# A change to a kernel

A Trainium2 kernel in Tile. Each change is traced through the code before it is run; then its result is given, and at the end why.

## The inputs

From the reference program:

~~~python
kernel_name = 'mk_conv_preact_d2_conv_nhwc768_6fa7ff'
def setup_inputs(seed: int = 0):
    np.random.seed(seed)
    _w = jnp.asarray
    def _rec_inputs():
        import jax
        import jax.numpy as jnp
        _gk = jax.random.key(seed)
        x = -0.0005963 + 1.001 * jax.random.normal(jax.random.fold_in(_gk, 1), (4, 32, 32, 768), jnp.float32)
        return x
    x = _rec_inputs()
    def _L0_conv_setup():
        import jax, jax.numpy as jnp
        import numpy as np
        NUM_HEADS = 12
        def _get_rel_pos(size: int, rel_pos: jnp.ndarray) -> jnp.ndarray:
            coords = jnp.arange(size)[:, None] - jnp.arange(size)[None, :] + (size - 1)
            return rel_pos[coords]
        key = jax.random.key(seed)
        ks = jax.random.split(key, 6)
        C = 768
        hd = C // NUM_HEADS
        H = W = 32
        x = jax.random.normal(ks[0], (4, H, W, C), dtype=jnp.float32)
        Wqkv = jax.random.normal(ks[1], (C, 3 * C), dtype=jnp.float32) * 0.02
        Wproj = jax.random.normal(ks[2], (C, C), dtype=jnp.float32) * 0.02
        bproj = jax.random.normal(ks[3], (C,), dtype=jnp.float32) * 0.02
        rel_pos_h = jax.random.normal(ks[4], (2 * H - 1, hd), dtype=jnp.float32) * 0.02
        rel_pos_w = jax.random.normal(ks[5], (2 * W - 1, hd), dtype=jnp.float32) * 0.02
        return {'x': x, 'Wqkv': Wqkv, 'Wproj': Wproj, 'bproj': bproj, 'rel_pos_h': rel_pos_h, 'rel_pos_w': rel_pos_w}
    _L0_conv_all = _L0_conv_setup()
    _L0_conv_in = {k: v for k, v in _L0_conv_all.items() if k in ('Wqkv', 'Wproj', 'bproj', 'rel_pos_h', 'rel_pos_w', )}
    del _L0_conv_all
    def _L1_conv_setup():
        import jax, jax.numpy as jnp
        import numpy as np
        NUM_HEADS = 12
        def _rel_index(size):
            return jnp.arange(size)[:, None] - jnp.arange(size)[None, :] + (size - 1)
        key = jax.random.key(seed)
        ks = jax.random.split(key, 7)
        B, H, W, C = (192, 14, 14, 768)
        d = C // NUM_HEADS
        L = 2 * 14 - 1
        return {'x': jax.random.normal(ks[0], (B, H, W, C), dtype=jnp.float32), 'qkv_w': jax.random.normal(ks[1], (3 * C, C), dtype=jnp.float32) * 0.02, 'qkv_b': jax.random.normal(ks[2], (3 * C,), dtype=jnp.float32) * 0.02, 'proj_w': jax.random.normal(ks[3], (C, C), dtype=jnp.float32) * 0.02, 'proj_b': jax.random.normal(ks[4], (C,), dtype=jnp.float32) * 0.02, 'rel_pos_h': jax.random.normal(ks[5], (L, d), dtype=jnp.float32) * 0.02, 'rel_pos_w': jax.random.normal(ks[6], (L, d), dtype=jnp.float32) * 0.02}
    _L1_conv_all = _L1_conv_setup()
    _L1_conv_in = {k: v for k, v in _L1_conv_all.items() if k in ('qkv_w', 'qkv_b', 'proj_w', 'proj_b', 'rel_pos_h', 'rel_pos_w', )}
    del _L1_conv_all
    return {
        "x": x,
        "L0_conv_Wqkv": _L0_conv_in["Wqkv"],
        "L0_conv_Wproj": _L0_conv_in["Wproj"],
        "L0_conv_bproj": _L0_conv_in["bproj"],
        "L0_conv_rel_pos_h": _L0_conv_in["rel_pos_h"],
        "L0_conv_rel_pos_w": _L0_conv_in["rel_pos_w"],
        "L1_conv_qkv_w": _L1_conv_in["qkv_w"],
        "L1_conv_qkv_b": _L1_conv_in["qkv_b"],
        "L1_conv_proj_w": _L1_conv_in["proj_w"],
        "L1_conv_proj_b": _L1_conv_in["proj_b"],
        "L1_conv_rel_pos_h": _L1_conv_in["rel_pos_h"],
        "L1_conv_rel_pos_w": _L1_conv_in["rel_pos_w"],
    }
~~~

## The kernel

This version passes the check below.

~~~python
from contextlib import ExitStack
import concourse.bass as bass
import concourse.tile as tile
from concourse import mybir
from concourse._compat import with_exitstack
FP = mybir.dt.float32
AF = mybir.ActivationFunctionType
ALU = mybir.AluOpType
ENGINES = {getattr(mybir.EngineType, e) for e in ("PE", "DVE", "Activation", "Pool", "SP")}
P = 128
B, HW, C = 4, 32, 768
S = HW * HW
NH, D = 12, 64
NC = C // P
NT = S // P
NG, GS = 32, C // 32
EPS = 1e-5
SCALE = D ** -0.5
HALF = 512
LAYERS = 2
NP = NH // 2
FULL = 2 * HW - 1
BIG = 3.0e38
NB = NC // 2
WIDE = HW + 4
ROWS = (slice(0, D), slice(D, P))
UNITS = 35
@with_exitstack
def attention_blocks(ctx: ExitStack, tc: tile.TileContext, a: dict, out: bass.AP):
    nc = tc.nc
    PSUM = bass.MemoryType.PSUM
    const = ctx.enter_context(tc.tile_pool(name="const", bufs=1))
    wpool = ctx.enter_context(tc.tile_pool(name="weights", bufs=1))
    wopool = ctx.enter_context(tc.tile_pool(name="wo", bufs=4))
    upool = ctx.enter_context(tc.tile_pool(name="unit", bufs=UNITS))
    qkpool = ctx.enter_context(tc.tile_pool(name="qk", bufs=2))
    vpool = ctx.enter_context(tc.tile_pool(name="v", bufs=3))
    scpool = ctx.enter_context(tc.tile_pool(name="sc", bufs=6))
    tmppool = ctx.enter_context(tc.tile_pool(name="tmp", bufs=1))
    tbpool = ctx.enter_context(tc.tile_pool(name="tb", bufs=2))
    ptpool = ctx.enter_context(tc.tile_pool(name="pt", bufs=2))
    relpool = ctx.enter_context(tc.tile_pool(name="rel", bufs=3))
    spool = ctx.enter_context(tc.tile_pool(name="sums", bufs=NC // 2))
    small = ctx.enter_context(tc.tile_pool(name="small", bufs=4))
    dram = ctx.enter_context(tc.tile_pool(name="scratch", bufs=1, space=bass.MemoryType.DRAM))
    dram4 = ctx.enter_context(tc.tile_pool(name="scratch4", bufs=5, space=bass.MemoryType.DRAM))
    dram2 = ctx.enter_context(tc.tile_pool(name="scratch2", bufs=2, space=bass.MemoryType.DRAM))
    ps_s = ctx.enter_context(tc.tile_pool(name="ps_s", bufs=2, space=PSUM))
    ps_m = ctx.enter_context(tc.tile_pool(name="ps_m", bufs=2, space=PSUM))
    mid = [dram.tile([C, S], FP, tag=f"mid{b}", name=f"mid{b}") for b in range(B)]
    srcs = [[a["x"][b] for b in range(B)], mid]
    dsts = [mid, [out[b] for b in range(B)]]
    images = [(l, b) for l in range(LAYERS) for b in range(B)]
    NI = len(images)
    NPAIR = NI * NP
    def unit(name):
        return upool.tile([P, HALF], FP, tag="u", name=name)
    xn_of = {im: [[None] * NC, [None] * NC] for im in range(NI)}
    w_of, wv_of, wo_of = {}, {}, {}
    def chunk(rows, c):
        return rows.rearrange("(p c) s -> p c s", c=NC)[:, c, :]
    def load_x(im, c, h):
        l, b = images[im]
        xn_of[im][h][c] = unit(f"xn_{im}_{c}_{h}")
        load_half(xn_of[im][h][c], l, b, c, h)
    def load_half(to, l, b, c, h):
        nc.sync.dma_start(out=to, in_=chunk(srcs[l][b], c)[:, h * HALF : (h + 1) * HALF])
    def weights_of(g, name):
        if (g, name) not in w_of:
            n = NC if name in "ac" else NB
            w_of[g, name] = wpool.tile([P, n, P], FP, tag=f"w{name}", name=f"w{name}_{g}")
        return w_of[g, name]
    def load_w(g, name):
        im, pair = divmod(g, NP)
        src = a[f"wqk{images[im][0]}"][pair, "ac".index(name)]
        nc.sync.dma_start(out=weights_of(g, name), in_=src.rearrange("p (c o) -> p c o", c=NC))
    def load_wv(g):
        im, pair = divmod(g, NP)
        w = wpool.tile([P, NC, 2 * P], FP, tag="wv", name=f"wv_{g}")
        wv_of[g] = w, None
        nc.sync.dma_start(
            out=w, in_=a[f"wv{images[im][0]}"][pair // 2].rearrange("p (c o) -> p c o", c=NC)
        )
    def combine(g, stage):
        wa, wc, t1, t2, t4 = (weights_of(g, name) for name in "ac124")
        sub = lambda to, x, y: nc.gpsimd.tensor_tensor(to, x, y, ALU.subtract)
        if stage == 0:
            sub(t1, wc[:, :NB], wa[:, :NB])
            sub(wc[:, :NB], wc[:, NB:], wc[:, :NB])
        else:
            sub(t2, wc[:, NB:], t1)
            sub(t4, wa[:, NB:], t2)
    def combine_values(g, stage):
        w, t2 = wv_of[g]
        sub = lambda to, x, y: nc.gpsimd.tensor_tensor(to, x, y, ALU.subtract)
        w11, w21 = w[:, :NB, :P], w[:, NB:, :P]
        w12, w22 = w[:, :NB, P:], w[:, NB:, P:]
        if stage == 0:
            sub(w11, w12, w11)
            sub(w12, w22, w12)
        else:
            t2 = wpool.tile([P, NB, P], FP, tag="w2", name=f"wv2_{g}")
            wv_of[g] = w, t2
            sub(t2, w22, w11)
            sub(w21, w21, t2)
    same_group = ptpool.tile([P, 2, 4, NT, 2, HW], FP, tag="pt", name="same_group")
    same_group = same_group.rearrange("p n r k h i -> p (n r k h i)")[:, :P]
    nc.gpsimd.memset(same_group, 1.0)
    for sign, base in ((1, 0), (-1, GS // NC - 1)):
        nc.gpsimd.affine_select(
            out=same_group, in_=same_group, pattern=[[-sign * (GS // NC), NG], [0, GS // NC]],
            compare_op=ALU.is_ge, fill=0.0, base=base, channel_multiplier=sign,
        )
    tabs = []
    for l in range(LAYERS):
        tab = const.tile([P, 2, 2 * HW], FP, tag=f"tab{l}", name=f"tab{l}")
        nc.gpsimd.memset(tab, 0.0)
        for i, ax in enumerate("hw"):
            src = a[f"rel{ax}{l}"]
            n = src.shape[1]
            nc.scalar.dma_start(out=tab[:, i, FULL - n : FULL], in_=src)
            if n < FULL:
                nc.scalar.copy(
                    tab[:, i, : FULL - n],
                    tab[:, i, FULL - n : FULL - n + 1].to_broadcast([P, FULL - n]),
                )
        nc.scalar.mul(tab, tab, 1.0 / SCALE)
        tabs.append(tab.rearrange("p a r -> p (a r)"))
    for c in range(NC):
        for h in range(2):
            load_x(0, c, h)
    for name in "ac":
        load_w(0, name)
    load_wv(0)
    bo = []
    for l in range(LAYERS):
        t = const.tile([P, NC], FP, tag=f"bo{l}", name=f"bo{l}")
        nc.sync.dma_start(out=t, in_=a[f"bo{l}"])
        bo.append(t)
    bqkv = const.tile([P, 3, NP], FP, tag="bqkv", name="bqkv")
    nc.sync.dma_start(out=bqkv, in_=a["bqkv1"].rearrange("p (k n) -> p k n", k=3))
    means = const.tile([P, NI, 2], FP, tag="means", name="means")
    half_stats = {}
    def stats(im, c, i, x):
        if im not in half_stats:
            half_stats[im] = small.tile([P, 2 * NC, 6], FP, tag="st", bufs=2, name=f"st_{im}"), set()
        st, done = half_stats[im]
        nc.vector.bn_stats(st[:, 2 * c + i, :], x)
        done.add((c, i))
        if len(done) == 2 * NC:
            nc.vector.bn_aggr(means[:, im, :], st.rearrange("p n s -> p (n s)"))
    def norm_first():
        for c in range(NC):
            for i in range(2):
                stats(0, c, i, xn_of[0][i][c])
        mean, var = means[:, 0, 0:1], means[:, 0, 1:2]
        work = small.tile([P, NC + 2], FP, tag="nrm", bufs=2, name="nrm_0")
        off, part, inv, shift, root, mid = (work[:, k : k + 1] for k in range(6))
        total = ps_m.tile([P, 2, HALF], FP, tag="m", name="groups_0")[:, :, 0]
        spare = ps_m.tile([P, 2, HALF], FP, tag="m", name="spare_0")
        def busy(x):
            nc.tensor.matmul(spare[:, 0, : x.shape[-1]], lhsT=same_group, rhs=x, start=True, stop=True)
        for c in (NB, NB):
            busy(xn_of[0][1][c])
        nc.tensor.matmul(total[:, 0:1], lhsT=same_group, rhs=mean, start=True, stop=True)
        nc.vector.scalar_tensor_tensor(off, total[:, 0:1], -NC / GS, mean, ALU.mult, ALU.add)
        nc.vector.scalar_tensor_tensor(part, off, off, var, ALU.mult, ALU.add)
        for _ in range(2):
            busy(same_group)
        nc.tensor.matmul(total[:, 1:2], lhsT=same_group, rhs=part, start=True, stop=True)
        for _ in range(4):
            busy(same_group)
        nc.vector.tensor_scalar(mid, total[:, 0:1], NC / GS, None, ALU.mult)
        nc.vector.tensor_scalar(inv, total[:, 1:2], NC / GS, EPS, ALU.mult, ALU.add)
        nc.scalar.activation(root, inv, AF.Sqrt)
        nc.vector.reciprocal(inv, root)
        nc.vector.tensor_scalar(shift, mid, inv, -1.0, ALU.mult, ALU.mult)
        def apply(c, h, scalar):
            x = xn_of[0][h][c]
            if scalar:
                nc.scalar.activation(x, x, AF.Identity, bias=shift, scale=inv)
            else:
                nc.vector.tensor_scalar(x, x, inv, shift, ALU.mult, ALU.add)
        def exponential_table():
            nc.scalar.activation(root, shift, AF.Exp, scale=0.0)
        return apply, exponential_table
    turned = [const.tile([P, HW], FP, tag=f"turned{k}", name=f"turned{k}") for k in range(3)]
    for t in turned:
        nc.gpsimd.memset(t, 0.0)
    def norm(im):
        work = small.tile([P, NC + 2], FP, tag="nrm", bufs=2, name=f"nrm_{im}")
        inv, shift, var = (work[:, k : k + 1] for k in range(3))
        w0, w1, w2 = turned
        n = GS // NC
        by_group = lambda x: x.rearrange("p (g k) -> p g k", k=n)
        def spread(to, x):
            total = work[:, : HW // n]
            nc.vector.tensor_reduce(total, by_group(x), mybir.AxisListType.X, ALU.add)
            nc.vector.tensor_scalar(
                by_group(to), total.unsqueeze(2).to_broadcast([P, HW // n, n]), 1.0 / n, None, ALU.mult
            )
        def group_means():
            nc.vector.tensor_copy(w0[:, :2], means[:, im, :])
            nc.vector.transpose(w1, w0)
            spread(w0, w1)
        def squares():
            nc.gpsimd.tensor_tensor(w1, w1, w0, ALU.subtract)
            nc.gpsimd.tensor_tensor(w1, w1, w1, ALU.mult)
        def group_variances():
            spread(w1, w1)
            nc.vector.transpose(w2, w0)
            nc.vector.transpose(w0, w1)
            nc.vector.tensor_scalar(var, w2[:, 1:2], w0[:, 0:1], EPS, ALU.add, ALU.add)
            nc.scalar.activation(inv, var, AF.Sqrt)
        def inverses():
            nc.vector.reciprocal(inv, inv)
            nc.vector.tensor_scalar(shift, w2[:, 0:1], inv, -1.0, ALU.mult, ALU.mult)
        def apply(c, h):
            x = xn_of[im][h][c]
            nc.scalar.activation(x, x, AF.Identity, bias=shift, scale=inv)
        return {6: group_means, 7: group_variances, 0: inverses}, squares, apply
    sum_tiles = {}
    def sums(im, which, c, engine=nc.gpsimd):
        x0, x1 = xn_of[im]
        if which != 1:
            sum_tiles[im, which, c] = spool.tile(
                [P, HALF], FP, tag=f"s{which}", name=f"s{which}_{im}_{c}"
            )
        s = lambda k: sum_tiles[im, k, c]
        to, x, y = {
            1: lambda: (x1[c], x1[c], x1[c + NB]),
            2: lambda: (s(2), x1[c], x0[c]),
            3: lambda: (s(3), x0[c], x1[c]),
            4: lambda: (s(4), x0[c + NB], s(2)),
        }[which]()
        engine.tensor_tensor(to, x, y, ALU.add if which == 1 else ALU.subtract)
    qk_of, v_of, rel_of, t_of = {}, {}, {}, {}
    class Crossed:
        def __init__(self, make):
            self.make, self.parts = make, None
        def part(self):
            self.parts = self.parts or self.make()
            self.last = next(self.parts, None)
        def between(self, scalar=False):
            x = self.last[:, 0:1]
            if scalar:
                nc.scalar.copy(x, x)
                return
            nc.vector.tensor_reduce(x, x, mybir.AxisListType.X, ALU.max)
    def crossed(t, pairs, two, kept=1):
        n = len(pairs)
        for half in range(2):
            for at in range(n):
                at = n - 1 - at if half else at
                for h in range(2):
                    h = h ^ half
                    to, w, x = two(t, pairs[at], h, ROWS[h ^ half])
                    nc.tensor.matmul(
                        to, lhsT=w, rhs=x, start=at == half == 0, stop=at == 0 and half == 1
                    )
            if half == 0:
                yield two(t, pairs[n - 1], 1, slice(0, P))[kept]
    def products(g, kind):
        im, pair = divmod(g, NP)
        wa, wc, t1, t2, t4 = (weights_of(g, name) for name in "ac124")
        x0, x1 = xn_of[im]
        s2, s3, s4 = ([sum_tiles.get((im, k, c)) for c in range(NB)] for k in (2, 3, 4))
        bias = images[im][0] > 0
        if kind == 0:
            for which, tag in enumerate("qk"):
                qk_of[g, which] = qkpool.tile([P, S], FP, tag=tag, name=f"{tag}_{g}")
        q, k = qk_of[g, 0], qk_of[g, 1]
        t = ps_m.tile([P, 2, HALF], FP, tag="m", name=f"pj_{g}_{kind}")
        ops = {
            0: ((wa, x0), (wa[:, NB:], x0[NB:])),
            1: ((t2, s2), (wc, s3)),
            2: ((t1, x1), (t4, x1[NB:])),
            3: ((wc[:, NB:], s4),),
        }[kind]
        if kind == 3:
            w, x = ops[0]
            for c in range(NB):
                for h, rows in enumerate(ROWS):
                    nc.tensor.matmul(
                        t[:, h, :], lhsT=w[rows, c, :], rhs=x[c][rows, :],
                        start=(c == 0), stop=(c == NB - 1),
                    )
        else:
            yield from crossed(t, range(NB), lambda t, c, h, rows: (
                t[:, h, :], ops[h][0][rows, c, :], ops[h][1][c][rows, :]
            ))
        qs = [q[:, :HALF], q[:, HALF:]]
        ks = [k.rearrange("p (a m) -> p a m", a=4)[:, :, i * P : (i + 1) * P] for i in range(2)]
        ts = [t[:, h, :] for h in range(2)]
        turned = lambda x: x.rearrange("p (m a) -> p a m", a=4)
        kept = qs[1].rearrange("p (a m) -> p a m", a=4)
        def add(to, x, y, which=None):
            if which is None or not bias:
                nc.vector.tensor_tensor(to, x, y, ALU.add)
            else:
                nc.vector.scalar_tensor_tensor(
                    to, x, bqkv[:, which, pair : pair + 1], y, ALU.add, ALU.add
                )
        ts = [turned(x) for x in ts]
        if kind == 0:
            nc.scalar.copy(kept, ts[0])
            add(turned(qs[0]), ts[1], kept, 0)
            early_positions.append(lambda: positions(g, 0))
        elif kind == 1:
            add(ks[0], ts[0], kept)
            add(ks[1], ts[1], ks[0])
        elif kind == 2:
            add(turned(qs[1]), ts[1], ks[1], 0)
            add(ks[0], ts[0], ks[0])
            add(ks[1], ts[0], ks[1], 1)
        else:
            add(ks[0], ts[0], ks[0], 1)
            add(ks[0], ts[1], ks[0])
            if g + 1 < NPAIR:
                later.append(lambda: load_w(g + 1, "c"))
    def values(g, kind):
        im = g // NP
        w, w2 = wv_of[g]
        x0, x1 = xn_of[im]
        s2, s3, s4 = ([sum_tiles.get((im, k, c)) for c in range(NB)] for k in (2, 3, 4))
        if kind in (0, 3):
            v_of[g + kind // 3] = vpool.tile([P, NT, P], FP, tag="v", name=f"v_{g + kind // 3}")
        w11, w21 = w[:, :NB, :P], w[:, NB:, :P]
        w12, w22 = w[:, :NB, P:], w[:, NB:, P:]
        blocks = range(4)
        t = ps_m.tile([P, 2, 4, P], FP, tag="m", name=f"pv_{g}_{kind}")
        if kind == 3:
            for b in blocks:
                for c in range(NB):
                    for h, rows in enumerate(ROWS):
                        nc.tensor.matmul(
                            t[:, h, b, :], lhsT=s4[c][rows, b * P : (b + 1) * P], rhs=w22[rows, c, :],
                            start=(b, c) == (0, 0), stop=(b, c) == (3, NB - 1),
                        )
        else:
            ops = {
                0: ((w11, x0), (w21, x0[NB:])),
                1: ((w2, s2), (w12, s3)),
                2: ((w11, x1), (w21, x1[NB:])),
            }[kind]
            yield from crossed(t, [(b, c) for b in blocks for c in range(NB)], lambda t, bc, h, rows: (
                t[:, h, bc[0], :], ops[h][1][bc[1]][rows, bc[0] * P : (bc[0] + 1) * P],
                ops[h][0][rows, bc[1], :],
            ), 2)
        y00, y10 = v_of[g][:, :4], v_of[g][:, 4:]
        if kind:
            y01, y11 = v_of[g + 1][:, :4], v_of[g + 1][:, 4:]
        ts = [t[:, h] for h in range(2)]
        add = lambda to, x, y: nc.vector.tensor_tensor(to, x, y, ALU.add)
        if kind == 0:
            nc.scalar.copy(y10, ts[0])
            add(y00, ts[1], y10)
        elif kind == 3:
            add(y01, ts[0], y10)
            add(y01, ts[1], y01)
        elif kind == 1:
            add(y11, ts[0], y10)
            add(y01, ts[0], y01)
            add(y11, ts[1], y11)
        else:
            add(y10, ts[1], y11)
            add(y01, ts[0], y01)
            add(y11, ts[0], y11)
            if g + 2 < NPAIR:
                later.append(lambda: load_wv(g + 2))
    def positions(g, i):
        l = images[g // NP][0]
        q = qk_of[g, 0]
        if i == 0:
            t_of[g] = dram2.tile([2 * P, HALF], FP, tag="tdr", name=f"tdr_{g}")
        ps = ps_m.tile([P, 2, 4, P], FP, tag="m", name=f"tp_{g}_{i}")
        for j in range(4):
            for h in range(2):
                rows = slice(h * D, (h + 1) * D)
                at = 4 * i + j
                nc.tensor.matmul(
                    ps[:, h, j, :], lhsT=q[rows, at * P : (at + 1) * P], rhs=tabs[l][rows, :],
                    start=True, stop=True,
                )
        t = tmppool.tile([P, 2 * HW, 2, 4], FP, tag="tmp", name=f"t_{g}_{i}")
        nc.scalar.copy(t, ps[:, :, :, 2 * HW :].rearrange("p h j r -> p r h j"))
        raw = tmppool.tile([P, 2, 4, WIDE], FP, tag="raw", name=f"raw_{g}_{i}")
        first = ps[:, :, 0, 2 * HW - WIDE - 4 * 4 * i : 2 * HW - 4 * 4 * i]
        nc.scalar.copy(
            raw, bass.AP(first.tensor, first.offset, [first.ap[0], first.ap[1], [P - 4, 4], [1, WIDE]])
        )
        return lambda: place_positions(g, i, t, raw)
    def place_positions(g, i, t, raw):
        nc.scalar.dma_start(
            out=t_of[g][i * P : (i + 1) * P, :], in_=t.rearrange("p r h j -> p (r h j)")
        )
        both = relpool.tile([P, 2, 2, 4, HW], FP, tag="rel", name=f"rel_{g}_{i}")
        rel, turned = both[:, 0], both[:, 1].rearrange("p h j r -> p (h j r)")
        rel_of[g, i] = rel, turned
        for y in range(4):
            rows = slice(y * HW, (y + 1) * HW)
            nc.scalar.copy(rel[rows], raw[rows, :, :, WIDE - 1 - HW - y : WIDE - 1 - y])
        later.append(lambda: diagonals(g, i))
    def diagonals(g, i):
        td = t_of[g]
        for y in range(4):
            src = bass.AP(
                td.tensor, td.offset + (i * P + HW * y) * HALF + (HW - 1) * 8,
                [[HALF - 8, HW], [1, 8 * HW]],
            )
            (nc.scalar if y % 2 and not g + i else nc.sync).dma_start(
                out=rel_of[g, i][1][y * HW : (y + 1) * HW], in_=src
            )
    sc_of, st_of, tb_of, pt_of, attn_of = {}, {}, {}, {}, {}
    def biases(g, n):
        (rel, turned), m = rel_of[g, n // 4], n % 4
        turned = turned.rearrange("p (l a h j) -> p h j a l", a=4, h=2, j=4)
        for h in range(2):
            sc = scpool.tile([P, HW, HW], FP, tag="sc", name=f"sc_{g}_{n}_{h}")
            sc_of[g, n, h] = sc
            shape = [P, 4, HW, 8]
            nc.gpsimd.tensor_tensor(
                sc.rearrange("p (a k) (u l) -> p a (k u) l", a=4, l=8),
                rel[:, h, m, :].unsqueeze(1).unsqueeze(3).to_broadcast(shape),
                turned[:, h, m].unsqueeze(2).to_broadcast(shape),
                ALU.add,
            )
    def scores(g, n):
        q, k = qk_of[g, 0], qk_of[g, 1]
        ps = [ps_s.tile([P, S], FP, tag="s", name=f"s_{g}_{n}_{h}") for h in range(2)]
        for i in range(2):
            cols = slice(i * HALF, (i + 1) * HALF)
            for h in range(2):
                rows = slice(h * D, (h + 1) * D)
                nc.tensor.matmul(
                    ps[h][:, cols], lhsT=q[rows, n * P : (n + 1) * P], rhs=k[rows, cols],
                    start=True, stop=True,
                )
        return lambda: exponentials(g, n, ps)
    def exponentials(g, n, ps):
        scale = SCALE if g // NP < B else SCALE * SCALE
        st = small.tile([P, 3, 2], FP, tag="sm", name=f"sm_{g}_{n}")
        st_of[g, n] = st
        for h in range(2):
            sc = sc_of[g, n, h].rearrange("p k j -> p (k j)")
            nc.vector.tensor_tensor_reduce(
                out=sc, in0=ps[h], in1=sc, scale=-scale, scalar=BIG, op0=ALU.add, op1=ALU.min,
                accum_out=st[:, 0, h : h + 1],
            )
            nc.scalar.activation(
                sc, sc, AF.Exp, bias=st[:, 0, h : h + 1], scale=-1.0,
                accum_out=st[:, 1, h : h + 1],
            )
    def divide(g, n):
        st = st_of[g, n]
        last = g + 1 == NPAIR
        nc.vector.reciprocal(st[:, 2, :], st[:, 1, :])
        for h in range(2):
            sc = sc_of[g, n, h].rearrange("p k j -> p (k j)")
            if h == 0 and n in (2, 4) and not last:
                nc.gpsimd.tensor_scalar(sc, sc, st[:, 2, h : h + 1], 1.0, ALU.mult, ALU.mult)
            else:
                nc.scalar.mul(sc, sc, st[:, 2, h : h + 1])
    def turn(g, n):
        tb = tbpool.tile([P, HW, 2, HW], FP, tag="tb", name=f"tb_{g}_{n}")
        for h in range(2):
            nc.vector.transpose(tb[:, :, h, :], sc_of[g, n, h])
        td = dram4.tile([P, S * 2], FP, tag="td", name=f"td_{g}_{n}")
        nc.sync.dma_start(out=td, in_=tb.rearrange("p k h i -> p (k h i)"))
        behind[(2, 1, 1, 0)[n % 4]].append(lambda queue=None: read_back(g, n, td, queue))
    def read_back(g, n, td, queue=None):
        quarter, u = divmod(n, 2)
        if u == 0:
            pt_of[g, quarter] = ptpool.tile(
                [P, 2, 4, NT, 2, HW], FP, tag="pt", name=f"pt_{g}_{quarter}"
            )
        (queue or nc.sync).dma_start(
            out=pt_of[g, quarter][:, u].rearrange("p r k h i -> p r (k h i)"),
            in_=td.rearrange("(r j) (a t) -> (j a) r t", r=4, a=4),
        )
    def weigh(g, quarters):
        if quarters[0] % 2 == 0:
            attn_of.setdefault(g, []).append(unit(f"attn_{g}_{quarters[0] // 2}"))
        n = len(quarters)
        av = ps_m.tile([P, S], FP, tag="m", name=f"av_{g}_{quarters[0]}")[:, : n * 2 * P]
        for at, quarter in enumerate(quarters):
            for k in range(NT):
                for h in range(2):
                    rows = slice(h * D, (h + 1) * D)
                    nc.tensor.matmul(
                        av[rows, at * 2 * P : (at + 1) * 2 * P], lhsT=v_of[g][:, k, rows],
                        rhs=pt_of[g, quarter].rearrange("p n r k h i -> p (n r) k h i")[:, :, k, h, :],
                        start=(k == 0), stop=(k == NT - 1),
                    )
        at = quarters[0] % 2 * 2 * P
        to = attn_of[g][quarters[0] // 2][:, at : at + n * 2 * P]
        im, pair = divmod(g, NP)
        if images[im][0] == 0:
            nc.vector.tensor_copy(to, av)
        else:
            nc.vector.tensor_scalar(to, av, bqkv[:, 2, pair : pair + 1], None, ALU.add)
    CUTS = [0, NC // 2, NC - 1, NC]
    LAST = NI - 1
    tables = {}
    def combined(l, o, stage, held={}):
        if stage == 0:
            tables[l, o] = dram.tile([4, P, NB * P], FP, tag=f"tw{l}_{o}", name=f"tw_{l}_{o}")
            held[l, o] = [unit(f"t{k}_{l}_{o}")[:, : NB * P] for k in range(4)]
            for k, t in enumerate(held[l, o]):
                nc.sync.dma_start(
                    out=t, in_=a[f"wo{l}"][o + k % 2 * NB][:, k // 2 * NB * P : (k // 2 + 1) * NB * P]
                )
            return
        b11, b12, b21, b22 = held[l, o]
        sub = lambda to, x, y: nc.gpsimd.tensor_tensor(to, x, y, ALU.subtract)
        if stage == 1:
            sub(b11, b12, b11)
            sub(b12, b22, b12)
        elif stage == 2:
            sub(b22, b22, b11)
            sub(b21, b21, b22)
        else:
            for k, t in enumerate((b11, b22, b12, b21)):
                nc.sync.dma_start(out=tables[l, o][k], in_=t)
    order = [
        (im, kind, o) for im in range(LAST)
        for kind, o in ("a0", "a1", "a2", "b0", "b1", "b2", "c0", "c1", "d0", "c2", "d1", "d2")
    ]
    order = [(im, kind, int(o)) for im, kind, o in order]
    order_of = {group: at for at, group in enumerate(order)}
    out_weights = {}
    def fetch_out(at):
        if at >= len(order):
            if at < len(order) + 2:
                fetch(3 + 4 * (at - len(order)))
            return
        im, kind, o = order[at]
        l = images[im][0]
        raw = lambda k: a[f"wo{l}"][o + k % 2 * NB][:, k // 2 * NB * P : (k // 2 + 1) * NB * P]
        made = lambda k: tables[l, o][k - 1]
        out_weights[im, kind, o] = []
        for k, src in enumerate({
            "a": lambda: (raw(0), made(3)), "b": lambda: (raw(2), made(2)),
            "c": lambda: (made(1), made(4)), "d": lambda: (raw(3),),
        }[kind]()):
            w = wopool.tile([P, NB, P], FP, tag="wo", name=f"wo_{im}_{kind}{o}_{k}")
            nc.sync.dma_start(out=w, in_=src.rearrange("p (c o) -> p c o", o=P))
            out_weights[im, kind, o].append(w)
    s3_of, kept_x, kept_y = {}, {}, {}
    def out_sums(im, which, c):
        part = lambda k, i: attn_of[im * NP + k * NB + c][i]
        if which == 3:
            s3_of[im, c] = unit(f"os3_{im}_{c}")
        to, x, y, op = {
            3: lambda: (s3_of[im, c], part(0, 0), part(0, 1), ALU.subtract),
            1: lambda: (part(0, 1), part(0, 1), part(1, 1), ALU.add),
            2: lambda: (part(0, 0), part(0, 1), part(0, 0), ALU.subtract),
            4: lambda: (part(1, 0), part(1, 0), part(0, 0), ALU.subtract),
        }[which]()
        nc.gpsimd.tensor_tensor(to, x, y, op)
    def out_product(im, kind, o):
        l = images[im][0]
        ws = out_weights[im, kind, o]
        half = lambda p, i: [attn_of[im * NP + p * NB + c][i] for c in range(NB)]
        t = ps_m.tile([P, 2, HALF], FP, tag="m", name=f"o{kind}_{im}_{o}")
        if kind == "d":
            for c in range(NB):
                for h, rows in enumerate(ROWS):
                    nc.tensor.matmul(
                        t[:, h, :], lhsT=ws[0][rows, c, :], rhs=half(1, 0)[c][rows],
                        start=(c == 0), stop=(c == NB - 1),
                    )
        else:
            xs = {
                "a": lambda: (half(0, 0), [s3_of[im, c] for c in range(NB)]),
                "b": lambda: (half(1, 0), half(0, 0)),
                "c": lambda: (half(0, 1), half(1, 1)),
            }[kind]()
            yield from crossed(t, range(NB), lambda t, c, h, rows: (
                t[:, h, :], ws[h][rows, c, :], xs[h][c][rows]
            ))
        t0, t1 = t[:, 0, :], t[:, 1, :]
        add = lambda to, x, y: nc.vector.tensor_tensor(to, x, y, ALU.add)
        def with_bias(to, x, y, o):
            nc.vector.scalar_tensor_tensor(to, x, bo[l][:, o : o + 1], y, ALU.add, ALU.add)
        if kind == "a":
            kept_x[o], kept_y[o] = unit(f"ox_{im}_{o}"), unit(f"oy_{im}_{o}")
            nc.vector.tensor_copy(kept_x[o], t0)
            add(kept_y[o], t1, kept_x[o])
        elif kind == "b":
            x, y, r = kept_x[o], kept_y[o], unit(f"or_{im}_{o}_0")
            with_bias(r, t0, x, o)
            add(x, t1, x)
            add(y, t1, y)
            complete(im, o, 0, r, 4 if o == 2 else 1)
        elif kind == "c":
            x, y, r = kept_x[o], kept_y[o], unit(f"or_{im}_{o}_1")
            add(x, t0, x)
            with_bias(r, t1, y, o)
            with_bias(y, t0, y, o + NB)
            complete(im, o, 1, r, 14 if o == 2 else 1)
            complete(im, o + NB, 1, y, 14 if o == 2 else 2)
        else:
            x = kept_x[o]
            with_bias(x, t0, x, o + NB)
            add(x, t1, x)
            complete(im, o + NB, 0, x, (3, 6, 14)[o])
        at = order_of[im, kind, o]
        ahead_by = {"d0": (2, 3), "c2": (3,), "d1": (), "d2": (2,)}
        for k in ahead_by.get(f"{kind}{o}", (2,)):
            early.append(lambda k=k: fetch_out(at + k))
    def complete(im, o, i, r, delay):
        l, b = images[im]
        if im + 1 == LAST and delay > 4:
            delay = 2
        def load():
            res = unit(f"res_{im}_{o}_{i}")
            load_half(res, l, b, o, i)
            at_sums.setdefault(here[0] + 1, []).append(lambda: add(res))
        def add(res):
            nc.gpsimd.tensor_tensor(res, res, r, ALU.add)
            at_start.setdefault(here[0] + 1, []).append(lambda: store(res))
        def store(res):
            nc.sync.dma_start(out=chunk(dsts[l][b], o)[:, i * HALF : (i + 1) * HALF], in_=res)
            if l + 1 < LAYERS:
                at_stats.setdefault(here[0], []).append(lambda: stats(im + B, o, i, res))
        at_start.setdefault(here[0] + delay, []).append(load)
    at_start, at_sums, at_stats, here = {}, {}, {}, [0]
    parts = [(o, i) for o in range(NC) for i in range(2)]
    res_of, sum_of = {}, {}
    fetched = [0, 0]
    def fetch(upto):
        l, b = images[LAST]
        while fetched[0] <= min(upto, len(parts) - 1):
            o, i = parts[fetched[0]]
            if i == 0:
                w = wopool.tile([P, NB, P], FP, tag="wo", name=f"wo_{LAST}_{o}")
                nc.sync.dma_start(
                    out=w, in_=a[f"wo{l}"][o][:, : NB * P].rearrange("p (c o) -> p c o", o=P)
                )
                for c in range(NB):
                    wo_of[LAST, o, c] = w[:, c, :]
            res_of[o, i] = unit(f"res_{LAST}_{o}_{i}")
            load_half(res_of[o, i], l, b, o, i)
            fetched[0] += 1
    def fetch_last():
        l = images[NI - 1][0]
        src = a[f"wo{l}"].rearrange("o p (c k) -> c p o k", c=NC)
        for c in range(NC // 2, NC):
            if c + 1 < NC:
                w = weights_of(NPAIR, "ac"[c - NC // 2])
            else:
                w = wpool.tile([P, NC, 2 * P], FP, tag="wv", name=f"w_last_{c}")[:, :, :P]
            nc.sync.dma_start(out=w, in_=src[c])
            for o in range(NC):
                wo_of[NI - 1, o, c] = w[:, o, :]
    def project_out_two(o):
        t = ps_m.tile([P, 2, HALF], FP, tag="m", name=f"oo_{o}")
        yield from crossed(t, range(NB), lambda t, c, i, rows: (
            t[:, i, :], wo_of[LAST, o, c][rows], attn_of[LAST * NP + c][i][rows],
        ))
        for i in range(2):
            put_result(0, o, i, t[:, i, :])
    def project_out(p, o, i):
        c0, c1 = CUTS[p : p + 2]
        t = ps_m.tile([P, S], FP, tag="m", name=f"o_{p}_{o}_{i}")[:, :HALF]
        for c in range(c0, c1):
            nc.tensor.matmul(
                t, lhsT=wo_of[LAST, o, c], rhs=attn_of[LAST * NP + c][i],
                start=(c == c0), stop=(c == c1 - 1),
            )
            if c < c1 - 1:
                yield True
        put_result(p, o, i, t)
        yield True
    def put_result(p, o, i, t):
        l, b = images[LAST]
        if p == 0:
            sum_of[o, i] = to = res_of[o, i]
            nc.vector.scalar_tensor_tensor(to, t, bo[l][:, o : o + 1], to, ALU.add, ALU.add)
        else:
            to = sum_of[o, i]
            nc.vector.tensor_tensor(to, t, to, ALU.add)
        if p == 2:
            nc.sync.dma_start(out=chunk(dsts[l][b], o)[:, i * HALF : (i + 1) * HALF], in_=to)
        if p == 0 and i == 1:
            fetch(2 * o + 9)
    early, later, early_positions = [], [], []
    behind = [[], [], [], []]
    def run(todo):
        while todo:
            todo.pop(0)()
    def prepare(g):
        first, kinds = (g - 1, (1, 2)) if g % 2 else (g, (0, 3))
        groups = {f"G{kind}": Crossed(lambda kind=kind: products(g, kind)) for kind in range(4)}
        for k, kind in enumerate(kinds):
            groups[f"V{k}"] = Crossed(lambda kind=kind: values(first, kind))
        return groups
    out_plan = {
        0: ("b0", "b1", None), 1: ("b2", "c0", None), 2: ("c1", "", "d0"), 3: ("c2", "d1", "d2"),
        4: ("a0", "", ""), 5: ("a1", "a2", None),
    }
    def out_groups(g):
        im, pair = divmod(g, NP)
        plan = out_plan[pair]
        if im == LAST and pair >= 4:
            make = [lambda o=o: project_out_two(o) for o in range(2)] if pair == 4 else [None, None]
        else:
            at = im if pair >= 4 else im - 1
            if at < 0:
                return {}
            make = [
                (lambda name=name: out_product(at, name[0], int(name[1]))) if name else None
                for name in plan if name is not None
            ]
        groups = [make_one and Crossed(make_one) for make_one in make]
        if len(groups) == 2:
            groups.append(groups[1])
        return dict(zip(("O0", "O1", "O next"), groups))
    def put_out(p, groups):
        return [(project_out(p, at // 2, at % 2), CUTS[p + 1] - CUTS[p]) for at in groups]
    def take(groups, n):
        while groups and n > 0:
            group, count = groups[0]
            if next(group, None) is None:
                groups.pop(0)
            else:
                groups[0] = (group, count - 1)
                n -= 1
        while groups and groups[0][1] == 0:
            for _ in groups.pop(0)[0]:
                pass
    streams = [(0, n) for n in range(6)] + [(1, 3), (1, 4), (2, 4), (2, 5), (3, 2), (3, 3)]
    loads = {
        (3, 5): ((0, 0),), (3, 6): ((0, 3),), (4, 0): ((0, 1), (0, 4)), (4, 1): ((1, 0), (1, 1), (0, 2)),
        (4, 2): ((1, 3), (1, 4), (0, 5)), (4, 3): ((1, 2), (1, 5)),
    }
    streams = {at: divmod(k, 2) for k, at in enumerate(streams)}
    out_sum_steps = {
        (4, 1): (0, 3, 0), (4, 2): (0, 3, 1), (4, 3): (0, 3, 2), (5, 2): (0, 1, 0), (5, 4): (0, 1, 1),
        (0, 3): (1, 1, 2), (0, 1): (1, 2, 0), (0, 2): (1, 2, 1), (0, 4): (1, 2, 2),
    }
    combining = {}
    for k in range(LAYERS * NB):
        for stage in range(4):
            combining.setdefault(NT + 4 * k + stage + (stage > 0), []).append((k // NB, k % NB, stage))
    applies = {
        1: ((0, 0), (0, 3)), 2: ((0, 1), (0, 4)), 3: ((1, 0), (1, 1), (0, 2)),
        4: ((1, 3), (1, 4), (0, 5)), 5: ((1, 2), (1, 5)),
    }
    sum_steps = {
        (4, 4): ((3, 0), (3, 1)),
        (4, 5): ((1, 0), (2, 0), (4, 0)),
        (4, 6): ((1, 1), (2, 1), (4, 1)),
        (4, 7): ((3, 2), (1, 2)),
        (5, 0): ((2, 2),),
        (5, 1): ((4, 2),),
    }
    with tc.manual_schedule(engines=ENGINES):
        apply, exponential_table = norm_first()
        for stage in range(2):
            combine(0, stage)
        for h in range(2):
            for c in range(NB):
                apply(c, h, False)
                apply(c + NB, h, True)
        exponential_table()
        for c in range(NB):
            sums(0, 3, c, nc.vector)
        for which in (1, 4):
            for c in range(NB):
                if which == 4:
                    sums(0, 2, c, nc.vector)
                sums(0, which, c)
        now = prepare(0)
        def both(*names):
            for name in names:
                now[name].part()
            for name in names:
                now[name].between(scalar="G0" in names)
            for name in names:
                now[name].part()
        both("G0", "V0")
        placing = [early_positions.pop()()]
        run(placing)
        both("G1", "G2")
        later.pop(0)()
        for stage in range(2):
            combine_values(0, stage)
        load_w(1, "a")
        now["G3"].part()
        positions(0, 1)()
        run(later)
        run(later)
        ahead = prepare(1)
        biases(0, 0)
        scores(0, 0)()
        ahead["G0"].part()
        ahead["G0"].between()
        divide(0, 0)
        biases(0, 1)
        held = []
        same = {
            0: ("O1 previous", "G0", "V0"), 4: ("G1", "G3", "G2"), 5: ("G2", "O0"),
            7: ("O0", "O1", "G0 next"),
        }
        plans = {**same, 1: ("V0", "V1"), 3: ("V1", "G1")}, {**same, 1: ("V0",), 3: ("G1", "V1")}
        first_plan = {
            **same, 0: ("G0", "V3"), 1: ("V0",), 2: ("V0", "V1"), 3: ("V1", "G1"),
        }
        before = {"V3": now["V1"]}
        units = [(g, n) for g in range(NPAIR) for n in range(NT)]
        for at, (g, n) in enumerate(units):
            im, pair = divmod(g, NP)
            end = im == LAST
            here[0] = at
            if n == 0:
                now = dict(ahead) if g + 1 < NPAIR else {}
                ahead = prepare(g + 2) if g + 2 < NPAIR else {}
                if g + 1 < NPAIR:
                    now.update(out_groups(g))
                now["O1 previous"], now["V3"] = before.get("O next"), before.get("V3")
                now["G0 next"] = ahead.get("G0")
                before = now
                if pair == 3 and not end:
                    stages, squares, apply = norm(im + 1)
                todo = []
                if g + 1 == NPAIR:
                    fetch_last()
                    todo = put_out(0, range(4, 12)) + put_out(1, range(12))
                    todo += put_out(2, range(0, 12, 2))
            shares = [3, 6, 0, 6, 6, 6, 0, 6]
            if not end:
                for h, c in loads.get((pair, n), ()):
                    load_x(im + 1, c, h)
            if (pair, n) in streams and im + 1 < B:
                c, i = streams[pair, n]
                x = unit(f"stream_{im + 1}_{c}_{i}")
                load_half(x, 0, im + 1, c, i)
                at_stats.setdefault(at + 2, []).append(
                    lambda im=im, c=c, i=i, x=x: stats(im + 1, c, i, x)
                )
            for part in combining.get(at, []):
                if part[2] % 3 == 0:
                    combined(*part)
            if (pair, n) == (4, 0) and im == 0:
                fetch_out(0)
                fetch_out(1)
            if n == 3 and 0 < g + 1 < NPAIR - 1:
                later.append(lambda: load_w(g + 2, "a"))
            if n not in (2, 6) or at == 2:
                for group in held:
                    group.between()
                held = []
            run(at_start.pop(at, []))
            run(early)
            early, later = later, early
            if at + 2 < len(units):
                biases(*units[at + 2])
            if pair == 2 and n < NB and im:
                out_sums(im - 1, 4, n)
            exps = scores(*units[at + 1]) if at + 1 < len(units) else None
            if n == 7:
                placing = []
            if n == 7 and g + 1 < NPAIR:
                placing.append(positions(g + 1, 1))
            if exps:
                exps()
            if n in (2, 7):
                run(placing)
            run(behind[0])
            behind.append(behind.pop(0))
            if (pair, n) in ((3, 7), (4, 0)) and not end:
                stages[n]()
            pieces = [now[name] for name in (plans[pair % 2] if g else first_plan).get(n, ()) if now.get(name)]
            if n == 0 and len(pieces) == 2:
                pieces.insert(0, None)
            def run_part(k):
                if k < len(pieces) and pieces[k]:
                    group = pieces[k]
                    started = group.parts is not None
                    group.part()
                    if not started and group.last is not None:
                        held.append(group)
            run_part(0)
            turn(g, n)
            done = 2 if n == 0 else len(pieces) if n == 1 or (n, pair % 2) == (3, 0) else 1
            for k in range(1, done):
                run_part(k)
            if n == 1:
                placing = [positions_of() for positions_of in early_positions]
                early_positions.clear()
            if (n, pair % 2) == (3, 0):
                for group in held:
                    group.between(scalar=True)
                held = []
            if at + 1 < len(units):
                divide(*units[at + 1])
            if n in (0, 1) and g + 1 < NPAIR:
                combine(g + 1, n)
            if n in (3, 5) and pair % 2 and g + 1 < NPAIR:
                combine_values(g + 1, n // 4)
            if pair == 4 and not end:
                for h, c in applies.get(n, ()):
                    apply(c, h)
            if not end:
                for which, c in sum_steps.get((pair, n), ()):
                    sums(im + 1, which, c)
            if (pair, n) in out_sum_steps:
                back, which, c = out_sum_steps[pair, n]
                if 0 <= im - back < LAST:
                    out_sums(im - back, which, c)
            for part in combining.get(at, []):
                if part[2] % 3:
                    combined(*part)
            run(at_sums.pop(at, []))
            run(at_stats.pop(at, []))
            if (pair, n) == (3, 6) and not end:
                stages[n]()
                squares()
            if (n, pair % 2) == (3, 1):
                for group in held:
                    group.between()
                held = []
            for k in range(done, len(pieces)):
                run_part(k)
            take(todo, shares[n])
            if n == 6:
                weigh(g, (0, 1))
            elif n == 2 and g:
                weigh(g - 1, (2, 3))
        for reads in behind:
            for read in reads:
                read(nc.scalar)
        take(todo, 24)
        for quarter in (2, 3):
            weigh(NPAIR - 1, (quarter,))
        todo = put_out(2, range(1, 12, 2))
        take(todo, len(todo))
def kernel(
    x, L0_conv_Wqkv, L0_conv_Wproj, L0_conv_bproj, L0_conv_rel_pos_h, L0_conv_rel_pos_w,
    L1_conv_qkv_w, L1_conv_qkv_b, L1_conv_proj_w, L1_conv_proj_b, L1_conv_rel_pos_h,
    L1_conv_rel_pos_w,
):
    import concourse.bacc as bacc
    import numpy as np
    from concourse.bass_utils import run_bass_kernel_spmd
    def by_pair(w):
        w = w.reshape(P, NC, 3, NP, P)[:, :, :2]
        return w.transpose(3, 2, 0, 1, 4).reshape(NP, 2, P, NC * P)
    def by_two(w):
        w = w[:, 2 * C :].reshape(P, NC, NP // 2, 2 * P)
        return w.transpose(2, 0, 1, 3).reshape(NP // 2, P, NC * 2 * P)
    def by_output(w):
        return w.reshape(NC, P, P, NC).transpose(3, 1, 0, 2).reshape(NC, P, NC * P)
    def table(r):
        r = np.asarray(r)[::-1].T
        return np.concatenate([r, r], axis=0)
    arrays = {
        "x": np.asarray(x).reshape(B, S, C).transpose(0, 2, 1),
        "wqk0": by_pair(np.asarray(L0_conv_Wqkv)),
        "wqk1": by_pair(np.asarray(L1_conv_qkv_w).T),
        "wv0": by_two(np.asarray(L0_conv_Wqkv)),
        "wv1": by_two(np.asarray(L1_conv_qkv_w).T),
        "wo0": by_output(np.asarray(L0_conv_Wproj)),
        "wo1": by_output(np.asarray(L1_conv_proj_w).T),
        "bqkv1": np.asarray(L1_conv_qkv_b).reshape(3 * NP, P).T,
        "bo0": np.asarray(L0_conv_bproj).reshape(P, NC),
        "bo1": np.asarray(L1_conv_proj_b).reshape(P, NC),
        "relh0": table(L0_conv_rel_pos_h),
        "relw0": table(L0_conv_rel_pos_w),
        "relh1": table(L1_conv_rel_pos_h),
        "relw1": table(L1_conv_rel_pos_w),
    }
    arrays = {n: np.ascontiguousarray(v) for n, v in arrays.items()}
    nc = bacc.Bacc("TRN2", target_bir_lowering=False, num_devices=1, dynamic_dma_scratch_size=1024)
    aps = {n: nc.dram_tensor(f"in_{n}", v.shape, FP, kind="ExternalInput").ap() for n, v in arrays.items()}
    out = nc.dram_tensor("out", (B, C, S), FP, kind="ExternalOutput").ap()
    with tile.TileContext(nc) as tc:
        attention_blocks(tc, aps, out)
    r = run_bass_kernel_spmd(nc, [{f"in_{n}": v for n, v in arrays.items()}], core_ids=[0])
    got = r.results[0]["out"]
    return np.ascontiguousarray(got.transpose(0, 2, 1)).reshape(B, HW, HW, C)
~~~

## The check

Each version is built for the chip and then run in the instruction-level simulator with its race detector on. The run must end, and the outputs must be finite and agree with the reference within bounds. A version can fail by a data race, a semaphore race, a deadlock, NaN or inf, wrong values, a read of memory that it has not written, or a refusal by the build. The simulator fills memory that was never written with NaN and refuses most reads of bytes that still belong to an earlier tile. Tile gives a tile its slot at its first write; tiles of one tag take their slots in the order in which the code first writes them, while other ready work may be reordered; a deadlock over slots is found when the kernel is built.

## Change 1, to the kernel above

~~~diff
--- before.py
+++ after.py
@@ -453,14 +453,10 @@
             )
     def divide(g, n):
         st = st_of[g, n]
-        last = g + 1 == NPAIR
         nc.vector.reciprocal(st[:, 2, :], st[:, 1, :])
         for h in range(2):
             sc = sc_of[g, n, h].rearrange("p k j -> p (k j)")
-            if h == 0 and n in (2, 4) and not last:
-                nc.gpsimd.tensor_scalar(sc, sc, st[:, 2, h : h + 1], 1.0, ALU.mult, ALU.mult)
-            else:
-                nc.scalar.mul(sc, sc, st[:, 2, h : h + 1])
+            nc.scalar.mul(sc, sc, st[:, 2, h : h + 1])
     def turn(g, n):
         tb = tbpool.tile([P, HW, 2, HW], FP, tag="tb", name=f"tb_{g}_{n}")
         for h in range(2):
@@ -522,6 +518,23 @@
         else:
             for k, t in enumerate((b11, b22, b12, b21)):
                 nc.sync.dma_start(out=tables[l, o][k], in_=t)
+    def single(l, o, which):
+        if (l, o) not in tables:
+            tables[l, o] = dram.tile([4, P, NB * P], FP, tag=f"tw{l}_{o}", name=f"tw_{l}_{o}")
+        raw = lambda k: a[f"wo{l}"][o + k % 2 * NB][:, k // 2 * NB * P : (k // 2 + 1) * NB * P]
+        made = lambda k: tables[l, o][k - 1]
+        x, y = (unit(f"t{k}_{l}_{o}_{which}")[:, : NB * P] for k in range(2))
+        for to, at in zip((x, y), {
+            1: lambda: (raw(1), raw(0)), 2: lambda: (raw(3), made(1)),
+            4: lambda: (raw(2), made(2)), 3: lambda: (raw(3), raw(1)),
+        }[which]()):
+            nc.sync.dma_start(out=to, in_=at)
+        at_sums.setdefault(here[0] + 2, []).append(
+            lambda: nc.gpsimd.tensor_tensor(x, x, y, ALU.subtract)
+        )
+        at_start.setdefault(here[0] + 3, []).append(
+            lambda: nc.sync.dma_start(out=made(which), in_=x)
+        )
     order = [
         (im, kind, o) for im in range(LAST)
         for kind, o in ("a0", "a1", "a2", "b0", "b1", "b2", "c0", "c1", "d0", "c2", "d1", "d2")
@@ -741,9 +754,14 @@
         (0, 3): (1, 1, 2), (0, 1): (1, 2, 0), (0, 2): (1, 2, 1), (0, 4): (1, 2, 2),
     }
     combining = {}
-    for k in range(LAYERS * NB):
-        for stage in range(4):
-            combining.setdefault(NT + 4 * k + stage + (stage > 0), []).append((k // NB, k % NB, stage))
+    for k in range(NB):
+        for stage, after in enumerate((0, 2, 3, 4)):
+            combining.setdefault(NT + 2 + 10 * k + after, []).append((0, k, stage))
+    singles = [(0, 3), (1, 3), (2, 3), (0, 1), (0, 2), (0, 4), (1, 1), (1, 2), (2, 1), (2, 2), (1, 4), (2, 4)]
+    singles = {
+        ((3 + k // 6) * NP + p) * NT + n: made
+        for k, (made, (p, n)) in enumerate(zip(singles, 2 * [(0, 1), (0, 4), (1, 2), (2, 4), (3, 2), (4, 0)]))
+    }
     applies = {
         1: ((0, 0), (0, 3)), 2: ((0, 1), (0, 4)), 3: ((1, 0), (1, 1), (0, 2)),
         4: ((1, 3), (1, 4), (0, 5)), 5: ((1, 2), (1, 5)),
@@ -843,6 +861,9 @@
             for part in combining.get(at, []):
                 if part[2] % 3 == 0:
                     combined(*part)
+            if at in singles:
+                made = singles[at]
+                at_start.setdefault(at, []).append(lambda made=made: single(LAYERS - 1, *made))
             if (pair, n) == (4, 0) and im == 0:
                 fetch_out(0)
                 fetch_out(1)
~~~

### Trace

1. The diff, in order.
- `divide`: the gpsimd `tensor_scalar` branch goes. Every head uses `nc.scalar.mul` on the `sc` tile with `st[:, 2, h]`.
- New `single(l, o, which)`: two `unit` tiles (tag `u`, 35 slots), two sync loads, a gpsimd subtract at +2, a sync store to `tables[l, o][which - 1]` at +3.
- `combining`: layer 0 only, stages at 10+10k plus 0, 2, 3, 4.
- `singles`: twelve tables for layer 1, in images 3 and 4.
- Main loop: `single` is appended to `at_start[at]`.

2. `divide`. Is an order lost? `sc` is written by ScalarE's Exp, scaled, and read by `nc.vector.transpose` in `turn`. `st[:, 2, :]` comes from the DVE reciprocal. All are tile accesses, so Tile draws the waits, and the operands (SBUF, [P,1] scale) are those already used at h=1. Closed.

3. Formulas. The old code has b11=raw(0), b12=raw(1), b21=raw(2), b22=raw(3). It makes T1=b12-b11, T3=b22-b12, T2=b22-T1, T4=b21-T2 and stores (T1, T2, T3, T4) as `made(1..4)`. In `single`: 1 is raw(1)-raw(0), 2 is raw(3)-made(1), 4 is raw(2)-made(2), 3 is raw(3)-raw(1). The four agree. `x - y` uses the same 384 columns per tile.

4. Layer 0 timing. k=0: load at 10, subtract 12 and 13, store 14. k=1: 20 to 24. k=2: 30, 32, 33, 34. Readers: `fetch_out(0)` and `fetch_out(1)` run at at=32 (pair 4, n 0) and read `made(3)` of o=0 and o=1, stored at 14 and 24. `fetch_out(2)` is queued when `a0` ends at n=7 (at=39), after 34. `b` and `c` come later still. No unwritten DRAM is read.

5. Layer 1 timing. Image 3: (0,3) at pair 0 n1, (1,3) at 0/4, (2,3) at 1/2, (0,1) at 2/4, (0,2) at 3/2, (0,4) at 4/0. Image 4: (1,1) 0/1, (1,2) 0/4, (2,1) 1/2, (2,2) 2/4, (1,4) 3/2, (2,4) 4/0. The first reader is `a0` of image 4, fetched during image 4 by `ahead_by` from image 3's last groups, or 3/… at the earliest, after image 3's tables. `b1` needs (1,2) and is fetched in image 4's pair 5; `c2` needs (2,4), stored at 4/3, and is fetched in image 5. All stores precede.

6. Closest chain: (1,2) at 0/4 reads `made(1)`, whose store is set for 0/1+3 = 0/4. Which comes first? The store lambda was appended to `at_start[0/4]` during 0/1; `single` is appended on reaching 0/4. `run` pops from the front, so the store is written first. Two DMAs on one queue are not ordered (the Trainium skill, DMA page), but `tables` is a DRAM pool tile and Tile tracks write then read, adding the completion wait. Other chains (0,1)→(0,2)→(0,4), (2,1)→(2,2)→(2,4), (1,2)→(1,4) have at least a full pair between them.

7. Slots of tag `u`, the risky resource: does a sync DMA wait for a slot that only a later sync DMA frees? Layer 0 first, at=35: x1 halves 6, next x 12, attention 8, `os3` 3, plus 4 just stored, 33. Fits.

8. Image 3, pair 0. Streams are off (`im + 1 < B` false). At 0/1: x 12, previous attention 11, `kept_x`/`kept_y` 6, single 2: 31. At 0/4: 12+12+6, the old x, two new: 33. At 0/6 one attention more while a y goes: at most 33. At 1/1, the unchanged peak: 12+12+6+1 and two r/res pairs, 35.

9. 1/2 is the tight one. `b0` ended at 0/7: res loaded 1/0, added 1/1, stored and measured by `stats` at 1/2. `b1` ended at 1/0: loaded 1/1, added 1/2. When `single` runs: 12+12+6+1, res0, r1, res1 = 34. x takes slot 35; y must wait. It is freed by `stats` of res0 on DVE or by the gpsimd add reading r1, both written later in the iteration. Does either need a sync DMA behind y? gpsimd before the add: `biases` for n=4, whose `sc` slots were freed by `turn` at n=1 and whose diagonals were issued at n=0. res1 was loaded at 1/1, ahead of y. DVE before `stats`: exponentials of n=3, `turn(g, 2)`, whose `tb` slot is freed by n=0's DMA, issued earlier, and the reciprocal in `divide(g, 3)`, which waits for ScalarE's Exp. No product piece runs at n=2. So both releases proceed and y goes on; a delay, no cycle.

10. After it, `weigh(g - 1, (2, 3))` takes one more: 12+12+6+2+res1+2 = 35, once res0 and r1 are gone. Its `pt` reads were issued by 1/0. Closed.

11. 2/4: x 12, previous attention 9, kept 5, attention 4, one res being stored, `b2`'s r and res, 33, plus 2: 35. Fits. 3/2: 12+9+4+5+3 = 33, plus 2: 35; the attention tile then takes a slot freed by the `c1` add. 3/3: 12+9+4+6, res, x, y, then the `d0` residual: 35. 3/5: 33 with the first next-x load.

12. 4/0 has no stream counterpart: x 12, next x 4, attention 7, previous attention for `d2` 3, leftovers r, y, two `kept_x` 4, single 2: 32. 4/2: 6+10+8+4+2+2 = 32. 4/3, with the loads before the store: 6+12+8+4+2+x = 33, then the third `os3` gives 34. Image 4 repeats these counts.

13. Engine neighbours: the added gpsimd subtracts at +2 read loads issued two steps before, and the stores at +3 follow them; no SP or Pool loop forms. gpsimd `tensor_tensor` works on SBUF only here, no PSUM. Names `t{k}_{l}_{o}_{which}` are distinct, and `made=made` binds each loop value.

14. Forecast: a pass. The riskiest access is y's load at 1/2 on a full `u` tag; the line closing it is `nc.gpsimd.tensor_tensor(res, res, r, ALU.add)` together with `stats(im + B, o, i, res)`, neither of which depends on sync work behind y. A miscount there would show as a deadlock.

Verdict before the run: it passes the check (chance of passing: 85 in 100).

### Result

The version passed the check. It also gave the right result on a Trainium2 chip.

## Why change 1 passed

A near version deadlocked:

~~~text
DeadlockException: Deadlock detected!
Tile t1_1_0_4_10864 (needed by I-10866, InstDMACopy from kernel.py::531) is waiting for a slot of tag 'u' of pool 'unit' (bufs=34); all of that tag's slots are held by attn_12_0_7297, attn_12_1_7598, attn_13_0_7829, attn_13_1_8151, attn_14_0_8386, attn_14_1_8680, attn_15_0_8925, attn_15_1_9273, attn_16_0_9524, attn_16_1_9803, attn_17_0_10035, attn_17_1_10367, attn_18_0_10594, ox_2_0_9604, ox_2_1_10116, ox_2_2_10186, oy_2_0_9605, oy_2_1_10117, oy_2_2_10187, res_2_0_0_10708, res_2_1_0_10787, t0_1_0_4_10863, xn_3_0_0_8843, xn_3_0_1_9124, xn_3_1_0_9043, xn_3_1_1_9126, xn_3_2_0_9128, xn_3_2_1_9308, [cut]
[cut]
~~~

From that version to this one:

~~~diff
--- before.py
+++ after.py
@@ -25,5 +25,5 @@
 WIDE = HW + 4
 ROWS = (slice(0, D), slice(D, P))
-UNITS = 34
+UNITS = 35
 @with_exitstack
 def attention_blocks(ctx: ExitStack, tc: tile.TileContext, a: dict, out: bass.AP):
@@ -520,5 +520,5 @@
                 nc.sync.dma_start(out=tables[l, o][k], in_=t)
     def single(l, o, which):
-        if which == 1:
+        if (l, o) not in tables:
             tables[l, o] = dram.tile([4, P, NB * P], FP, tag=f"tw{l}_{o}", name=f"tw_{l}_{o}")
         raw = lambda k: a[f"wo{l}"][o + k % 2 * NB][:, k // 2 * NB * P : (k // 2 + 1) * NB * P]
@@ -758,6 +758,9 @@
         for stage, after in enumerate((0, 2, 3, 4)):
             combining.setdefault(NT + 2 + 10 * k + after, []).append((0, k, stage))
-    singles = [(o, which) for o in range(NB) for which in (1, 2, 4, 3)]
-    singles = {3 * NP * NT + 5 * k: single for k, single in enumerate(singles)}
+    singles = [(0, 3), (1, 3), (2, 3), (0, 1), (0, 2), (0, 4), (1, 1), (1, 2), (2, 1), (2, 2), (1, 4), (2, 4)]
+    singles = {
+        ((3 + k // 6) * NP + p) * NT + n: made
+        for k, (made, (p, n)) in enumerate(zip(singles, 2 * [(0, 1), (0, 4), (1, 2), (2, 4), (3, 2), (4, 0)]))
+    }
     applies = {
         1: ((0, 0), (0, 3)), 2: ((0, 1), (0, 4)), 3: ((1, 0), (1, 1), (0, 2)),
@@ -860,5 +863,6 @@
                     combined(*part)
             if at in singles:
-                single(LAYERS - 1, *singles[at])
+                made = singles[at]
+                at_start.setdefault(at, []).append(lambda made=made: single(LAYERS - 1, *made))
             if (pair, n) == (4, 0) and im == 0:
                 fetch_out(0)
~~~

The tight place is tag `u` at pair 1, `n` = 2 of image 3. The near version's message gives the steady state there: 12 `xn_3`, counting the cut names, 13 `attn`, 6 `ox`/`oy`, `res_2_0_0`, `res_2_1_0` and `t0_1_0_4`. That is 34 of `bufs=34`, and `t1_1_0_4` is the 35th.

That version called `single(LAYERS - 1, *singles[at])` before `run(at_start.pop(at, []))`. The store of `res_2_0_0` sits in that list, and the store of `res_2_1_0` comes one unit later. Both are `nc.sync` DMAs placed behind t1's load on the same queue, so neither residual could leave. `or_2_1_0` is not in the list, so the gpsimd add had most likely already released it.

The passing version also runs a `single` at this unit, `(2, 3)`. Two lines protect it. `UNITS = 35` makes 33 + 2 fit. `at_start.setdefault(at, []).append(...)` puts `single` after the first residual's store, which was appended a unit earlier; that store and `stats` then release the slot. By this count `UNITS = 35` alone would remove the cycle at this unit. The order alone would not: later in the unit `attn_18_1` is first written on DVE, ahead of the `stats` that releases `res_2_1_0`, and 12 + 14 + 6 + 1 + 2 = 35 slots are then needed. Neither line was run alone.

Deciding rule, from the code and the message: a load waiting for a slot must not stand in front of the DMA that frees it.

The trace in hindsight. The forecast was right. Step 9 decided it: it found the tight unit and showed the gpsimd add gives y a slot without sync work behind y, which the message supports, since no `or_2_1_0` is held.

Step 5 is false: "fetched in image 4's pair 5". `b1` is fetched by `a2`, whose second part runs at pair 0, `n` = 0 of image 5. Step 6 is false: "at least a full pair between". (0,1) at 2/4 to (0,2) at 3/2 is six units, as is (0,2) to (0,4); a pair has eight. Both stores still come first. Step 9 is also wrong in "whose diagonals were issued at n=0": they are appended to `later` at `n` = 7 after the swap of `early` and `later`, so they run at `n` = 1, which is still ahead of y's load.

Step 9 left unsaid that `res_2_0_0` also needs its store, which stands ahead of `single`. The pass settles the doubts over slots in steps 7 to 12.

To carry over. When a change adds loads into a nearly full tag, count the slots at the tightest unit and check that each tile due to leave has its releasing DMA ahead of the new load on that queue.
